# A change to a kernel

A Trainium2 kernel in Tile. Each change is traced through the code before it is run; then its result is given, and at the end why.

## The inputs

From the reference program:

~~~python
kernel_name = 'mk_macaron_d4_jaxref_r8_46a4c3'
~~~

The reference program's inputs, by name, type and shape:

~~~text
L0_attn_x: float32 [2, 1024, 128]
L0_attn_log_A: float32 [128]
L0_attn_B_w: float32 [128, 128]
L0_attn_B_b: float32 [128]
L0_attn_C_w: float32 [128, 128]
L0_attn_C_b: float32 [128]
L0_ffn_cn_w1: float32 [128, 128]
L0_ffn_cn_b1: float32 [128]
L0_ffn_cn_w2: float32 [128, 64]
L0_ffn_cn_b2: float32 [64]
L0_ffn_cn_w3: float32 [64, 32]
L0_ffn_cn_b3: float32 [32]
L0_ffn_cn_w4: float32 [32, 1]
L0_ffn_cn_b4: float32 [1]
L0_ffn_gc_w1: float32 [128, 64]
L0_ffn_gc_b1: float32 [64]
L0_ffn_gc_w2: float32 [64, 32]
L0_ffn_gc_b2: float32 [32]
L0_ffn_gc_w3: float32 [32, 1]
L0_ffn_gc_b3: float32 [1]
L0_ffn_adaptive_range: float32 [1]
L1_attn_Wq: float32 [128, 128]
L1_attn_bq: float32 [128]
L1_attn_Wk: float32 [128, 128]
L1_attn_bk: float32 [128]
L1_attn_Wv: float32 [128, 128]
L1_attn_bv: float32 [128]
L1_attn_Wo: float32 [128, 128]
L1_attn_bo: float32 [128]
L1_ffn_router_w: float32 [128, 8]
L1_ffn_up_w: float32 [7, 128, 512]
L1_ffn_gate_w: float32 [7, 128, 512]
L1_ffn_down_w: float32 [7, 512, 128]
L1_ffn_shared_up_w: float32 [128, 512]
L1_ffn_shared_gate_w: float32 [128, 512]
L1_ffn_shared_down_w: float32 [512, 128]
L2_attn_norm_w: float32 [128]
L2_attn_norm_b: float32 [128]
L2_attn_qkv_w: float32 [384, 128]
L2_attn_qkv_b: float32 [384]
L2_attn_proj_w: float32 [128, 128]
L2_attn_proj_b: float32 [128]
L2_ffn_w1_w: float32 [512, 128]
L2_ffn_w1_s: float32 [512]
L2_ffn_w2_w: float32 [512, 128]
L2_ffn_w2_s: float32 [512]
L2_ffn_h1_w: float32 [512, 512]
L2_ffn_h1_s: float32 [512]
L2_ffn_h2_w: float32 [512, 512]
L2_ffn_h2_s: float32 [512]
L2_ffn_w3_w: float32 [128, 512]
L2_ffn_w3_s: float32 [128]
L3_attn_norm1_w: float32 [128]
L3_attn_norm2_w: float32 [128]
L3_attn_g_wq: float32 [128, 128]
L3_attn_g_kv_down: float32 [128, 32]
L3_attn_g_k_up: float32 [32, 32]
L3_attn_g_v_up: float32 [32, 32]
L3_attn_g_wo: float32 [128, 128]
L3_attn_l_wq: float32 [128, 128]
L3_attn_l_wk: float32 [128, 32]
L3_attn_l_wv: float32 [128, 32]
L3_attn_l_wo: float32 [128, 128]
L3_ffn_Wg: float32 [128, 32]
L3_ffn_W1: float32 [32, 128, 64]
L3_ffn_W2: float32 [32, 64, 128]
L3_ffn_W3: float32 [32, 128, 64]
L3_ffn_Ws1: float32 [128, 128]
L3_ffn_Ws2: float32 [128, 128]
L3_ffn_Ws3: float32 [128, 128]
~~~

## The kernel

This version passes the check below. Parts that the changes do not touch are left out, as marked.

~~~python
from contextlib import ExitStack
import numpy as np
import concourse.bass as bass
import concourse.tile as tile
from concourse import bass_utils, mybir
from concourse.bass import ds, ts
F32 = mybir.dt.float32
F32R = mybir.dt.float32r
BF16 = mybir.dt.bfloat16
I32 = mybir.dt.int32
AF = mybir.ActivationFunctionType
ALU = mybir.AluOpType
# ... lines 13 to 15 left out
T = 2048
NT = 16
D = 128
# ... lines 19 to 25 stand in the diff
        self.at, self.parts, self.n = {}, [], 0
    def add(self, name, a):
        a = np.asarray(a)
        if a.ndim == 1:
            a = a[:, None]
        self.at[name] = (self.n, a.shape[0], a.shape[1])
        self.parts.append(a)
        self.n += a.shape[1]
    def array(self):
        out = np.zeros((128, self.n), np.float32)
        for (o, r, c), a in zip(self.at.values(), self.parts):
# ... lines 37 to 40 left out
def host_layout(i):
# ... lines 42 to 47 left out
    a.add("w1", f["L0_ffn_cn_w1"])
    a.add("w2", f["L0_ffn_cn_w2"])
    w3 = np.zeros((128, 64), np.float32)
    w3[:64, :32] = f["L0_ffn_cn_w3"]
    w3[64:, 32:] = f["L0_ffn_cn_w3"]
    a.add("w3", w3)
    w4 = np.zeros((64, 2, 128), np.float32)
# ... lines 55 to 135 left out
    for key, base in (("grope", 1000000.0), ("lrope", 10000.0)):
# ... lines 137 to 146 left out
    def hid(w):
        e = w.reshape(-1, w.shape[-2] // 128, 128, w.shape[-1])
# ... lines 149 to 153 left out
    extra["l2w"] = np.concatenate(
        [f["L2_ffn_w1_w"].T, f["L2_ffn_w2_w"].T]
        + [hid(np.ascontiguousarray(f[f"L2_ffn_{n}_w"].T)) for n in ("h1", "h2", "w3")],
# ... lines 157 to 160 left out
    w1, w3 = pairs(f["L3_ffn_W1"]), pairs(f["L3_ffn_W3"])
    w2 = f["L3_ffn_W2"].reshape(16, 2, 64, 128).transpose(2, 1, 0, 3).reshape(128, 2048)
    parts = [w[:, 512 * g : 512 * g + 512] for g in range(4) for w in (w1, w3, w2)]
# ... lines 164 to 166 left out
    arrays["x"] = f["L0_attn_x"].reshape(T, D)
    return arrays, {n: p.at for n, p in packs.items()}
class Net:
    def __init__(self, tc, ctx, ins, out, at):
        self.tc, self.nc, self.ctx, self.ins, self.out, self.at = tc, tc.nc, ctx, ins, out, at
        self.const = self.pool("const", 1)
# ... lines 173 to 178 stand in the diff
        pass
    def tp(self, name, bufs, **k):
        if k.get("space") is not DRAM:
            k["reuse_waits"] = "tile"
        return self.tc.tile_pool(name=name, bufs=bufs, **k)
    def pool(self, name, bufs, **k):
        return self.ctx.enter_context(self.tp(name, bufs, **k))
    def psum(self, shape=(128, 512), dt=F32, tag="ps", bufs=None):
        self.uid += 1
        bufs = self.ps_bufs if bufs is None else bufs
        return self.ps.tile(list(shape), dt, name=f"{tag}_{self.uid}", tag=tag, bufs=bufs)
    def t(self, pool, tag, shape, dt=F32, bufs=None):
        self.uid += 1
        k = {} if bufs is None else {"bufs": bufs}
        return pool.tile(list(shape), dt, name=f"{tag}_{self.uid}", tag=tag, **k)
    def load_pack(self, pool, name, engines=None):
        n = self.ins[name].shape[1]
        tl = pool.tile([128, n], F32, name="w_" + name, tag="w_" + name)
        self.nc.sync.dma_start(tl, self.ins[name])
        def get(key):
            o, r, c = self.at[name][key]
            return tl[:r, o : o + c]
        return get
    def setup(self):
        nc = self.nc
        self.X = self.const.tile([128, NT, D], F32, name="X")
        xv = self.ins["x"].rearrange("(t p) d -> p t d", p=128)
        for c in range(CH):
            nc.scalar.dma_start(self.X[:, 4 * c : 4 * c + 4, :], xv[:, 4 * c : 4 * c + 4, :])
        self.ident = self.const.tile([128, 128], F32, name="ident")
        nc.sync.dma_start(self.ident, self.ins["ident"])
    def finish(self):
# ... lines 211 to 243 stand in the diff
            self.nc.tensor.transpose(p[:, i * 128 : i * 128 + 128], src[:, i, :], self.ident)
        return p
    def ln_T(self, c):
        y = self.t(self.lnp, "ln_y", [128, 4, D])
        self.ln_tok(self.X[:, 4 * c : 4 * c + 4, :], 4, y)
        return self.transposes(y, 4)
    def l0_prep(self, c):
        nc = self.nc
        A = self.A = self.load_pack(c, "pa")
        hb = c.tile([128, 2], F32, name="l0_hb")
        nc.vector.tensor_scalar(hb[:, 0:1], A("b4"), 0.5, None, ALU.mult)
        nc.vector.tensor_scalar(hb[:, 1:2], A("gb3"), 0.5, None, ALU.mult)
        self.l0_hb = hb
        cc = c.tile([128, 2], F32, name="l0_c")
        nc.vector.scalar_tensor_tensor(cc[:, 0:1], A("range"), 0.3, A("sgn"), ALU.mult, ALU.mult)
        nc.vector.scalar_tensor_tensor(cc[:, 1:2], A("range"), 0.7, A("sgn"), ALU.mult, ALU.mult)
        self.l0_c = cc
        sg = c.tile([128, 1], F32, name="l0_sg")
        nc.vector.tensor_scalar(sg, A("sgn"), 0.1, None, ALU.mult)
        self.l0_sg = sg
        sa = c.tile([128, 1], F32, name="l0_sa")
        nc.scalar.activation(sa, A("logA"), AF.Tanh, scale=0.5)
# ... lines 266 to 396 stand in the diff
    def rush(self):
        while self.side is not None:
            self.tick()
    def weave(self, *its):
        its = list(its)
        while its:
            its = [it for it in its if next(it, self) is not self]
    def split(self, hi, lo, src, hi_eng, lo_eng):
        if hi_eng is self.nc.scalar:
            hi_eng.copy(hi, src)
        else:
            hi_eng.tensor_copy(hi, src)
        lo_eng.tensor_tensor(lo, src, hi.bitcast(F32), ALU.subtract)
    def mm3(self, out, wh, wl, xh, xl, start=True, stop=True):
        mm = self.nc.tensor.matmul
        mm(out, wh, xh, start=start, stop=False)
        mm(out, wh, xl, start=False, stop=False)
        mm(out, wl, xh, start=False, stop=stop)
    def l1_gates(self, side):
        nc = self.nc
        self.l1cx, self.l1up = ExitStack(), False
        P = self.l1cx.enter_context(self.tp("l1w", 1, side=side))
# ... lines 419 to 421 left out
        dp = self.l1cx.enter_context(self.tp("l1d", 1, space=DRAM))
        self.Y = dp.tile([T, D], F32, name="l1Y")
        self.R = [dp.tile([T + 128, D], F32, name=f"l1R{k}") for k in range(2)]
# ... lines 425 to 430 left out
        z = P.tile([128, 1, D], F32, name="l1z")
        nc.gpsimd.memset(z, 0.0)
        for e in (7, 0, 1, 2, 3, 4, 5, 6):
# ... lines 434 to 436 left out
            if e < 2:
                nc.sync.dma_start(self.R[e].rearrange("(t p) d -> p t d", p=128), z.to_broadcast([128, NT + 1, D]))
# ... lines 439 to 445 stand in the diff
        self.upH = P.tile([128, 8 * 512], F32R, name="upH")
        self.upL = P.tile([128, 8 * 512], F32R, name="upL")
# ... lines 448 to 451 left out
            self.nc.sync.dma_start(self.dn[:, s], self.ins["l1down"][:, s])
            yield
# ... lines 454 to 483 stand in the diff
        V = nc.vector
        if not self.l1cx:
            self.weave(self.l1_gates(self.rest))
        ups = iter(()) if self.l1up else self.l1_ups(self.rest)
        next(ups, None)
        if then:
            self.side = then()
        if self.hl is None:
            self.l1_heads(self.work)
        B = self.B
        with ExitStack() as cx:
            P1 = self.l1aP = cx.enter_context(self.tp("l1a", 1, side=self.work))
            P = cx.enter_context(self.tp("l1b", 2, side=self.work))
# ... lines 497 to 565 stand in the diff
                    pf[:, 0].unsqueeze(2).to_broadcast([128, NT, 128]),
# ... lines 567 to 586 stand in the diff
                        oo[:, t],
                        pt[:, t].rearrange("p a j -> p (a j)"),
                        start=(t == 0),
# ... lines 590 to 604 stand in the diff
                    end[0:1, 0:7].unsqueeze(1).to_broadcast([1, NB, 7]),
# ... lines 606 to 639 stand in the diff
                            hs[j][:, 128 * i : 128 * i + 128],
                            self.dn[:, 7 * 512 + 128 * j : 7 * 512 + 128 * j + 128],
                            start=(j == 0),
                            stop=(j == 3),
# ... lines 644 to 650 stand in the diff
                    out=gt,
                    out_offset=None,
# ... lines 653 to 655 left out
                tp = self.psum()
                nc.tensor.transpose(tp[:, 0:128], gt, self.ident)
                xh = self.t(P, "xh", [128, 128], F32R, bufs=4)
                xl = self.t(P, "xl", [128, 128], F32R, bufs=4)
                self.split(xh, xl, tp[:, 0:128], nc.scalar, nc.vector)
                return j, xh, xl
            def hidden(j, xh, xl):
                self.mark(f"blk{j}")
                r = nc.values_load(
                    state["bi"][0:1, j : j + 1],
                    engines=(mybir.EngineType.PE,),
# ... lines 667 to 674 left out
                sg = self.t(P, "sg", [128, 512])
                nc.scalar.activation(sg, g, AF.Silu)
                h = self.t(P, "hb", [128, 4, 128], bufs=4)
                V.tensor_tensor(h.rearrange("p a b -> p (a b)"), sg, u, ALU.mult)
                return j, r, h
            def turn(j, r, h):
                hp = self.transposes(h, 4)
                ht = self.t(P, "ht", [128, 512])
                nc.scalar.copy(ht, hp)
                return j, r, ht
            def result(j, r, ht):
# ... lines 686 to 695 left out
                nc.scalar.copy(os_, o[:, 0:128])
                nc.gpsimd.indirect_dma_start(
                    out=self.R[j % 2][:, :],
                    out_offset=bass.IndirectOffsetOnAxis(ap=state["dst"][:, j : j + 1], axis=0),
                    in_=os_,
# ... lines 701 to 718 stand in the diff
                    hid.append(hidden(*got.pop(0)))
                if ready:
                    result(*ready.pop(0))
                if j + 2 < NB:
                    got.append(fetch(j + 2))
                self.tick()
                if len(hid) > 1 or j >= NB:
                    ready.extend(turn(*a) for a in hid[:1])
# ... lines 727 to 737 stand in the diff
                V.tensor_tensor(rt[0], rt[0], rt[1], ALU.add)
# ... lines 739 to 744 stand in the diff
        self.work, self.rest = "right", "left"
        self.l1_ffn(lambda: self.l2_first("right"))
    def l1_keys(self):
        nc = self.nc
        self.akcx = ExitStack()
        P = self.akcx.enter_context(self.tp("ak", 1, side="right"))
# ... lines 751 to 755 left out
    def l1_attn(self):
        nc = self.nc
# ... lines 758 to 763 stand in the diff
            P1 = cx.enter_context(self.tp("aa1", 1, side="right"))
            self.side = self.l1_gates("left")
            self.tick()
            self.l1_heads("left")
            P = cx.enter_context(self.tp("aa2", 2, side="left"))
# ... lines 769 to 777 left out
            sg = P1.tile([128, 8, 2, 4, 32], F32, name="stg")
            sgR = sg.bitcast(F32R)
            Mt = P1.tile([128, 8, 4, 32], F32, name="Mt")
            MtR = Mt.bitcast(F32R)
            V.memset(sg, 0.0)
            V.memset(sg[:, :, 1, :, 24:26], 1.0)
            V.memset(Mt, 0.0)
            qks = {}
            def qkv(b):
# ... lines 787 to 789 left out
                for c in range(2):
                    yp = self.ln_T(2 * b + c)
# ... lines 792 to 877 left out
            def pass2(u):
# ... lines 879 to 882 left out
                for a in range(2):
                    av = self.psum(tag="av", bufs=AV)
                    end = 512 * a + 512
                    for kc in range(4 * a + 3, -1, -1):
# ... lines 887 to 889 left out
                        for j in range(4):
# ... lines 891 to 894 left out
                            if kc >= 4 * a:
                                nc.gpsimd.affine_select(
# ... lines 897 to 901 left out
                                    base=0,
# ... lines 903 to 935 left out
            heads = (v for c in range(2) for v in self.l1_head(c))
            at1 = at2 = 0
            ahead, last, done = (v for it in (q0, p0) for v in it), 0, 0
            while at2 < 8 * 144:
                if at1 < 8 * 144 and at1 - at2 < (30 if at2 < 40 else LAG):
                    u, at = at1 // 144, at1 % 144
# ... lines 942 to 967 left out
        self.akcx = None
    def attn_half(self, P, av, ot, g, eng):
        V = self.nc.vector
# ... lines 971 to 982 left out
    def proj_tok(self, P, o, t0, w, bias=None, X=None):
# ... lines 984 to 987 left out
        xs = (self.X if X is None else X)[:, t0 : t0 + 4, :]
# ... lines 989 to 995 left out
    def feat_out(self, P, yT, c, X=None):
        p = self.transposes(yT.rearrange("p (n f) -> p n f", f=128), 4)
        xs = (self.X if X is None else X)[:, 4 * c : 4 * c + 4, :].rearrange("p n f -> p (n f)")
        self.nc.vector.tensor_tensor(xs, xs, p, ALU.add)
    def load_split(self, P, name, at, n, step=512):
        nc = self.nc
        H = P.tile([128, n], F32R, name=f"{name}H{at}")
        L = P.tile([128, n], F32R, name=f"{name}L{at}")
        def steps():
# ... lines 1005 to 1013 left out
        self.l2cx = ExitStack()
        P = self.l2cx.enter_context(self.tp("l2w", 1, side=side))
        self.H = self.load_pack(P, "ph")
        self.E = self.load_pack(P, "pe")
# ... lines 1018 to 1022 left out
    def l2(self):
        nc = self.nc
        V, S = nc.vector, nc.scalar
        if not self.l2cx:
            self.weave(self.l2_first("right"))
        H = self.H
        with ExitStack() as cx:
            PW = cx.enter_context(self.tp("l2w2", 1, side="right"))
            *w2, side = self.load_split(PW, "l2w", 1024, 4096 + 512)
            route = self.l3_first("left")
# ... lines 1033 to 1040 left out
            def hl(src):
# ... lines 1042 to 1121 left out
        self.l2cx = None
    def l2_attn(self, P, b):
        nc, E = self.nc, self.E
        V, S = nc.vector, nc.scalar
        mm = nc.tensor.matmul
# ... lines 1127 to 1172 left out
        W = self.t(P, "W", [128, 128])
# ... lines 1174 to 1190 left out
        self.l3cx = ExitStack()
        P = self.l3P = self.l3cx.enter_context(self.tp("l3w", 1, side=side))
# ... lines 1193 to 1206 left out
        self.routed, self.w3 = {}, {}
# ... lines 1208 to 1211 left out
        H, L, steps = self.load_split(P, "l3w", 1536 * g, 3 * n)
        self.w3[g] = H, L, n
        return steps
    def l3_route(self, c, ps):
        nc, M, P = self.nc, self.M, self.l3P
        V, S = nc.vector, nc.scalar
        mm = nc.tensor.matmul
        cnt = self.cnt
        yt = self.t(P, "yt", [128, 4, D], bufs=1)
# ... lines 1221 to 1227 left out
        yh = self.t(P, "yh", [128, 512], F32R, bufs=2)
        yl = self.t(P, "yl", [128, 512], F32R, bufs=2)
# ... lines 1230 to 1235 left out
        def sm(tag, shape=(128, 4, 32), dt=F32):
# ... lines 1237 to 1245 left out
        sums = sm("sums", (128, 4))
# ... lines 1247 to 1288 left out
    def l3_ffn(self, then=iter(())):
        nc = self.nc
        V, S = nc.vector, nc.scalar
        mm = nc.tensor.matmul
        if not self.l3cx:
            self.weave(self.l3_first("left"))
        with ExitStack() as cx:
# ... lines 1296 to 1311 left out
            def hidden(c, e):
# ... lines 1313 to 1324 left out
                hl = self.t(P, "hl", [128, 512], F32R, bufs=3)
                self.split(hh, hl, h, S, nc.gpsimd)
                return c, e, hh, hl
            def result(c, e, hh, hl):
# ... lines 1329 to 1331 left out
                if e == 16:
                    yT = self.t(P, "yT", [128, 512], bufs=1)
                    S.activation(yT, acc[c], AF.Copy, scale=0.5)
                    self.feat_out(P, yT, c)
            def route(c):
                return self.l3_route(c, self.psum)
# ... lines 1338 to 1361 left out
        self.l3cx = None
    def l3_attn_first(self, side):
        nc = self.nc
        V = nc.vector
        self.nacx = ExitStack()
        P = self.naP = self.nacx.enter_context(self.tp("na0", 1, side=side))
        N = self.N = self.load_pack(P, "pn")
        self.sg = P.tile([128, 4, 5, 4, 32], F32, name="sg")
# ... lines 1370 to 1376 left out
        w1 = P.tile([128, 192], F32, name="nw1")
# ... lines 1378 to 1388 left out
    def l3_heads(self, n, b):
        nc, N, P, sg = self.nc, self.N, self.naP, self.sg
        V, S = nc.vector, nc.scalar
        mm = nc.tensor.matmul
        rope = N("lrope" if n else "grope").rearrange("p (t w d) -> p t w d", t=8, w=2)
        R, kp, vp, qs = self.nb[b]
        def tile(tag, shape):
            return self.t(P, tag, shape, bufs=1)
        for c in range(2):
# ... lines 1398 to 1401 left out
            st = self.t(self.st, "n_st", [128, 4, 6])
            mv = self.t(self.st, "n_mv", [128, 4, 2])
# ... lines 1404 to 1414 left out
            yp = self.transposes(a, 4)
# ... lines 1416 to 1447 left out
            sh, sr = (z.rearrange("p t j g d -> p t (j g) d") for z in (sg, sgR))
# ... lines 1449 to 1465 left out
    def l3_attn(self):
        nc = self.nc
        V, S = nc.vector, nc.scalar
        mm = nc.tensor.matmul
# ... lines 1470 to 1473 left out
        N = self.N
        with ExitStack() as cx:
# ... lines 1476 to 1490 left out
            def out(n, b, g, av, a):
                ot = ots[n, b]
                self.attn_half(P, av, ot[:, 4 * a : 4 * a + 4], g, V if n == 0 else S)
                if g == 3:
                    R = self.nb[b][0]
                    self.proj_tok(P, ot[:, 4 * a : 4 * a + 4, :], 4 * a, N("lo" if n else "go"), X=R)
                    if n:
                        t0 = 8 * b + 4 * a
                        xs = self.X[:, t0 : t0 + 4, :]
# ... lines 1500 to 1503 left out
            def whole(b, g):
                if g == 0:
                    ots[0, b] = self.t(P, "ot", [128, 8, 128])
                _, kp, _, qs = self.nb[b]
                for a in range(2):
                    av = self.psum(tag="av", bufs=AV)
                    end = 512 * a + 512
                    for kc in range(4 * a + 3, -1, -1):
# ... lines 1512 to 1514 left out
                        for j in range(4):
# ... lines 1516 to 1519 left out
                            if kc >= 4 * a:
                                nc.gpsimd.affine_select(
# ... lines 1522 to 1526 left out
                                    base=0,
# ... lines 1528 to 1539 left out
            def near(b, g):
                if g == 0:
                    ots[1, b] = self.t(P, "ot", [128, 8, 128])
                _, kp, _, qs = self.nb[b]
# ... lines 1544 to 1580 left out
            def beside(main, it, every):
                for k, _ in enumerate(main):
                    if k % every == every - 1:
                        next(it, None)
                    self.tick()
                for _ in it:
                    pass
# ... lines 1588 to 1598 left out
        self.nacx.close()
        self.nacx = None
STAGES = ["l0", "l1_ffn", "l1_attn", "l1_ffn2", "l2", "l3_ffn1", "l3_attn", "l3_ffn"]
def build(tc, ins, out, at, stages=None):
    with ExitStack() as ctx:
        net = Net(tc, ctx, ins, out, at)
        net.setup()
        for s in STAGES if stages is None else stages:
            with net.tp("ps", 1, space=PSUM) as net.ps:
# ... lines 1608 to 1614 stand in the diff
    import concourse.bacc as bacc
    from concourse.bass_utils import run_bass_kernel_spmd
    arrays, at = host_layout(inputs)
    nc = bacc.Bacc("TRN2", target_bir_lowering=False, num_devices=1)
    feeds, ins = {}, {}
    for name, a in arrays.items():
        a = np.ascontiguousarray(a)
        feeds[f"in_{name}_dram"] = a
        ins[name] = nc.dram_tensor(f"in_{name}_dram", a.shape, mybir.dt.from_np(a.dtype), kind="ExternalInput").ap()
    out = nc.dram_tensor("out_0_dram", (T, D), F32, kind="ExternalOutput").ap()
    with tile.TileContext(nc) as tc:
        build(tc, ins, out, at)
    r = run_bass_kernel_spmd(nc, [feeds], core_ids=[0])
    return r.results[0]["out_0_dram"].reshape(np.asarray(inputs["L0_attn_x"]).shape)
~~~

## The check

Each version is built for the chip and then run in the instruction-level simulator with its race detector on. The run must end, and the outputs must be finite and agree with the reference within bounds. A version can fail by a data race, a semaphore race, a deadlock, NaN or inf, wrong values, a read of memory that it has not written, or a refusal by the build. The simulator fills memory that was never written with NaN and refuses most reads of bytes that still belong to an earlier tile. Tile gives a tile its slot at its first write; tiles of one tag take their slots in the order in which the code first writes them, while other ready work may be reordered; a deadlock over slots is found when the kernel is built.

## Change 1, to the kernel above

~~~diff
--- before.py
+++ after.py
@@ -19,7 +19,8 @@
 CH = 4
 LN_EPS = 1e-5
 NB = 22
-LEAD = 3
+LATENCY = 127
+START = 7700, 7700, 11700, 13700
 GATES = 4
 class Pack:
     def __init__(self):
@@ -173,6 +174,7 @@
         self.st = self.pool("st", 4)
         self.lnp = self.pool("lnp", 1)
         self.uid = 0
+        self.pool_copy = False
         self.side = self.l1cx = self.l2cx = self.l3cx = self.nacx = self.hl = self.akcx = None
         self.work, self.rest = "left", "right"
     def mark(self, label):
@@ -211,33 +213,76 @@
         ov = self.out.rearrange("(t p) d -> p t d", p=128)
         for c in range(CH):
             self.nc.sync.dma_start(ov[:, 4 * c : 4 * c + 4, :], self.X[:, 4 * c : 4 * c + 4, :])
-    def rsqrt(self, v, n, eps, mul=1.0):
+    def rsqrt_steps(self, v, n, eps, mul=1.0):
         V = self.nc.vector
+        small = "V", 75 + n
         ve = self.t(self.st, "rs_v", [128, n])
-        V.tensor_scalar(ve, v, mul, eps, ALU.mult, ALU.add)
         y = self.t(self.st, "rs_y", [128, n])
         a = self.t(self.st, "rs_a", [128, n])
+        yield small
+        V.tensor_scalar(ve, v, mul, eps, ALU.mult, ALU.add)
+        yield small
         V.tensor_scalar(y.bitcast(I32), ve.bitcast(I32), -0.5, float(0x5F3759DF), ALU.mult, ALU.add)
+        yield small
         V.tensor_tensor(a, y, y, ALU.mult)
+        yield small
         V.tensor_tensor(a, a, ve, ALU.mult)
+        yield small
         V.scalar_tensor_tensor(a, a, -10.0 / 3.0, a, ALU.add, ALU.mult)
+        yield small
         V.scalar_tensor_tensor(y, a, 5.0, y, ALU.add, ALU.mult)
+        yield small
         V.scalar_tensor_tensor(a, y, 0.375 * 0.375, y, ALU.mult, ALU.mult)
+        yield small
         V.scalar_tensor_tensor(a, a, -0.5 * 0.375, ve, ALU.mult, ALU.mult)
+        yield small
         V.scalar_tensor_tensor(y, a, 1.5 * 0.375, y, ALU.add, ALU.mult)
         return y
-    def ln_tok(self, x, n, out, eng="dve"):
-        nc = self.nc
+    def all(self, steps):
+        while True:
+            try:
+                next(steps)
+            except StopIteration as e:
+                return e.value
+    def rsqrt(self, *a):
+        return self.all(self.rsqrt_steps(*a))
+    def ln_steps(self, x, n, out):
+        V = self.nc.vector
         st = self.t(self.st, "ln_st", [128, n, 6])
         mv = self.t(self.st, "ln_mv", [128, n, 2])
         for i in range(n):
-            nc.vector.bn_stats(st[:, i, :], x[:, i, :])
+            yield "V", 202, 0
+            V.bn_stats(st[:, i, :], x[:, i, :])
         for i in range(n):
-            nc.vector.bn_aggr(mv[:, i, :], st[:, i, :])
-        r = self.rsqrt(mv[:, :, 1], n, LN_EPS)
+            yield "V", 75, 0
+            V.bn_aggr(mv[:, i, :], st[:, i, :])
+        r = yield from self.rsqrt_steps(mv[:, :, 1], n, LN_EPS)
         for i in range(n):
-            e = {"pool": nc.gpsimd, "dve": nc.vector}[eng]
-            e.tensor_scalar(out[:, i, :], x[:, i, :], mv[:, i, 0:1], r[:, i : i + 1], ALU.subtract, ALU.mult)
+            yield "V", 256, 0
+            V.tensor_scalar(out[:, i, :], x[:, i, :], mv[:, i, 0:1], r[:, i : i + 1], ALU.subtract, ALU.mult)
+    def ln_tok(self, *a):
+        self.all(self.ln_steps(*a))
+    def timed(self, *streams, spare=()):
+        free, now = {}, 0
+        live = [[0, next(s, self), s, 0] for s in streams] + [[0, ("P", 0), s, 0] for s in spare]
+        while True:
+            for r in live:
+                while r[1] is None:
+                    r[0] = max(r[0], now)
+                    r[1] = next(r[2], self)
+                    if r[1] is None:
+                        break
+            live = [r for r in live if r[1] is not self]
+            if all(r[2] in spare for r in live):
+                return
+            at, _, i = min((max(r[0], free.get(r[1][0], 0)), r[3], i) for i, r in enumerate(live) if r[1] is not None)
+            r = live[i]
+            eng, took = r[1][:2]
+            now = at
+            free[eng] = at + took
+            r[0] = at + took + (LATENCY if len(r[1]) == 2 else 0)
+            r[3] += took
+            r[1] = next(r[2], self)
     def transposes(self, src, n):
         p = self.psum()
         for i in range(n):
@@ -266,131 +311,150 @@
         self.l0_af = c.tile([128, 512], F32, name="l0_af")
         nc.vector.memset(self.l0_af, 0.5)
         nc.vector.tensor_scalar(self.l0_af, self.l0_af, sa, 0.5, ALU.mult, ALU.add)
-    def l0_ffn(self, P, b):
+    def l0_turned(self, P, b, k, engine="A", sums=None):
+        c = 2 * b + k
+        ln = self.t(P, f"ln{c}", [128, 4, D])
+        yield from self.ln_steps(self.X[:, 4 * c : 4 * c + 4, :], 4, ln)
+        yield "P", 430
+        p = self.transposes(ln, 4)
+        y = self.t(P, f"cur{c}", [128, 512], bufs=2)
+        yield "A", 570
+        self.nc.scalar.activation(y, p, AF.Copy, accum_out=sums)
+        return y
+    def l0_ffn(self, P, b, k, sh):
         nc, A = self.nc, self.A
         mm = nc.tensor.matmul
         V, S = nc.vector, nc.scalar
-        K2 = range(2)
-        cur = {}
-        sums = self.t(self.st, "l0_sum", [128, 2])
-        ln = self.t(P, f"ln{b}", [128, 8, D], bufs=1)
-        self.ln_tok(self.X[:, 8 * b : 8 * b + 8, :], 8, ln)
-        yield
-        for k in K2:
-            yp = self.transposes(ln[:, 4 * k : 4 * k + 4, :], 4)
-            cur[k] = self.t(P, f"cur{b}", [128, 512], bufs=4)
-            S.activation(cur[k], yp, AF.Copy, accum_out=sums[:, k : k + 1])
-            yield
-        tot = self.t(self.st, "l0_tot", [128, 1])
-        V.tensor_tensor(tot, sums[:, 0:1], sums[:, 1:2], ALU.add)
-        ab = None
+        c = 2 * b + k
+        def tile(tag, shape):
+            return self.t(P, f"{tag}{c}", shape)
+        if "sums" not in sh:
+            sh["sums"] = self.t(self.st, "l0_sum", [128, 2])
+            sh["n"] = 0
+        cur = yield from self.l0_turned(P, b, k, sums=sh["sums"][:, k : k + 1])
+        sh["n"] += 1
         for cyc in range(3):
-            sw, h1, h2, h3, th = {}, {}, {}, {}, {}
-            for k in K2:
-                sw[k] = self.t(P, f"S{b}", [128, 512])
-                nc.sync.dma_start(sw[k][0:64, :], cur[k][64:128, :])
-                nc.sync.dma_start(sw[k][64:128, :], cur[k][0:64, :])
-                p = self.psum()
-                mm(p, A("w1"), cur[k], start=True, stop=True)
-                h1[k] = self.t(P, f"h1{b}", [128, 512])
-                S.activation(h1[k], p, AF.Gelu, bias=A("b1"))
-            if cyc == 0:
-                p = self.psum()
-                mm(p[:64, 0:1], A("gw1"), tot, start=True, stop=True)
+            sw = tile("S", [128, 512])
+            nc.sync.dma_start(sw[0:64, :], cur[64:128, :])
+            nc.sync.dma_start(sw[64:128, :], cur[0:64, :])
+            yield "P", 860
+            p = self.psum()
+            mm(p, A("w1"), cur, start=True, stop=True)
+            h1 = tile("h1", [128, 512])
+            yield "A", 570
+            S.activation(h1, p, AF.Gelu, bias=A("b1"))
+            if cyc == 0 and k == 1:
+                while sh["n"] < 2:
+                    yield None
+                yield "V", 75
+                tot = self.t(self.st, "l0_tot", [128, 1])
+                V.tensor_tensor(tot, sh["sums"][:, 0:1], sh["sums"][:, 1:2], ALU.add)
+                yield "P", 10
+                q = self.psum()
+                mm(q[:64, 0:1], A("gw1"), tot, start=True, stop=True)
                 g1 = self.t(self.st, "l0_g1", [64, 1])
-                S.activation(g1, p[:64, 0:1], AF.Gelu, bias=A("gb1"), scale=1.0 / 1024)
-            yield
-            for k in K2:
-                p = self.psum()
-                for j in range(2):
-                    mm(p[64 * j : 64 * j + 64, 0:256], A("w2"), h1[k][:, 256 * j : 256 * j + 256], start=True, stop=True)
-                h2[k] = self.t(P, f"h2{b}", [128, 256])
-                S.activation(h2[k], p[:, 0:256], AF.Gelu, bias=A("b2"))
-            if cyc == 0:
-                p = self.psum()
-                mm(p[:32, 0:1], A("gw2"), g1, start=True, stop=True)
+                yield "A", 150
+                S.activation(g1, q[:64, 0:1], AF.Gelu, bias=A("gb1"), scale=1.0 / 1024)
+            yield "P", 450
+            p = self.psum()
+            for j in range(2):
+                mm(p[64 * j : 64 * j + 64, 0:256], A("w2"), h1[:, 256 * j : 256 * j + 256], start=True, stop=True)
+            h2 = tile("h2", [128, 256])
+            yield "A", 360
+            S.activation(h2, p[:, 0:256], AF.Gelu, bias=A("b2"))
+            if cyc == 0 and k == 1:
+                yield "P", 10
+                q = self.psum()
+                mm(q[:32, 0:1], A("gw2"), g1, start=True, stop=True)
                 g2 = self.t(self.st, "l0_g2", [32, 1])
-                S.activation(g2, p[:32, 0:1], AF.Gelu, bias=A("gb2"))
-            yield
-            for k in K2:
-                p = self.psum()
-                mm(p[:64, 0:256], A("w3"), h2[k], start=True, stop=True)
-                h3[k] = self.t(P, f"h3{b}", [64, 256])
-                S.activation(h3[k], p[:64, 0:256], AF.Gelu, bias=A("b3"))
-            if cyc == 0:
-                p = self.psum()
-                mm(p[:, 0:1], A("gw3"), g2, start=True, stop=True)
+                yield "A", 150
+                S.activation(g2, q[:32, 0:1], AF.Gelu, bias=A("gb2"))
+            yield "P", 430
+            p = self.psum()
+            mm(p[:64, 0:256], A("w3"), h2, start=True, stop=True)
+            h3 = h1[:64, 0:256]
+            yield "A", 360
+            S.activation(h3, p[:64, 0:256], AF.Gelu, bias=A("b3"))
+            if cyc == 0 and k == 1:
+                yield "P", 10
+                q = self.psum()
+                mm(q[:, 0:1], A("gw3"), g2, start=True, stop=True)
                 g3 = self.t(self.st, "l0_g3", [128, 1])
-                S.activation(g3, p[:, 0:1], AF.Tanh, bias=self.l0_hb[:, 1:2], scale=0.5)
-                ab = self.t(self.st, "l0_ab", [128, 1])
-                V.scalar_tensor_tensor(ab, g3, self.l0_c[:, 1:2], self.l0_sg, ALU.mult, ALU.add)
-            yield
-            for k in K2:
-                p = self.psum()
-                for j in range(2):
-                    mm(p[:, 256 * j : 256 * j + 256], A("w4")[:, 128 * j : 128 * j + 128], h3[k], start=True, stop=True)
-                th[k] = self.t(P, f"th{b}", [128, 512])
-                S.activation(th[k], p, AF.Tanh, bias=self.l0_hb[:, 0:1], scale=0.5)
-                m = self.t(P, f"m{b}", [128, 512])
-                V.tensor_scalar(m, th[k], self.l0_c[:, 0:1], ab, ALU.mult, ALU.add)
-                V.tensor_tensor(m, m, sw[k], ALU.mult)
-                new = self.t(P, f"cur{b}", [128, 512], bufs=4)
-                V.tensor_tensor(new, m, cur[k], ALU.add)
-                cur[k] = new
-            yield
-        for k in K2:
-            self.half_out(cur[k], 2 * b + k)
-            yield
-    def half_out(self, yT, c):
-        p = self.transposes(yT.rearrange("p (n f) -> p n f", f=128), 4)
+                yield "A", 150
+                S.activation(g3, q[:, 0:1], AF.Tanh, bias=self.l0_hb[:, 1:2], scale=0.5)
+                yield "V", 75
+                sh["ab"] = self.t(self.st, "l0_ab", [128, 1])
+                V.scalar_tensor_tensor(sh["ab"], g3, self.l0_c[:, 1:2], self.l0_sg, ALU.mult, ALU.add)
+            yield "P", 860
+            p = self.psum()
+            for j in range(2):
+                mm(p[:, 256 * j : 256 * j + 256], A("w4")[:, 128 * j : 128 * j + 128], h3, start=True, stop=True)
+            th = tile("th", [128, 512])
+            yield "A", 570
+            S.activation(th, p, AF.Tanh, bias=self.l0_hb[:, 0:1], scale=0.5)
+            while "ab" not in sh:
+                yield None
+            base = tile("ln", [128, 4, D]).rearrange("p t d -> p (t d)")
+            nc.gpsimd.scalar_tensor_tensor(base, sw, sh["ab"], cur, ALU.mult, ALU.add)
+            yield "V", 660
+            V.scalar_tensor_tensor(th, th, self.l0_c[:, 0:1], sw, ALU.mult, ALU.mult)
+            cur = self.t(P, f"cur{c}", [128, 512], bufs=2)
+            yield "V", 600
+            V.tensor_tensor(cur, th, base, ALU.add)
+        yield "P", 430
+        p = self.transposes(cur.rearrange("p (n f) -> p n f", f=128), 4)
         xs = self.X[:, 4 * c : 4 * c + 4, :].rearrange("p n f -> p (n f)")
-        self.nc.vector.scalar_tensor_tensor(xs, p, 0.5, xs, ALU.mult, ALU.add)
-    def l0_attn(self, P, b):
+        yield "V", 600
+        V.scalar_tensor_tensor(xs, p, 0.5, xs, ALU.mult, ALU.add)
+    def l0_attn(self, P, b, k, sh):
         nc, A = self.nc, self.A
         mm = nc.tensor.matmul
-        prev = None
-        bxs = []
-        ln = self.t(P, f"ln{b}", [128, 8, D], bufs=1)
-        self.ln_tok(self.X[:, 8 * b : 8 * b + 8, :], 8, ln)
-        yield
-        for k in range(2):
-            yp = self.transposes(ln[:, 4 * k : 4 * k + 4, :], 4)
-            y = self.t(P, f"h1{b}", [128, 512])
-            nc.scalar.copy(y, yp)
-            xs = self.X[:, 8 * b + 4 * k : 8 * b + 4 * k + 4, :]
-            nc.gpsimd.tensor_tensor(xs, xs, A("Cb").unsqueeze(1).to_broadcast([128, 4, 128]), ALU.add)
-            p = self.psum()
-            mm(p, A("BwT"), y, start=True, stop=True)
-            bx = self.t(P, f"th{b}", [128, 512])
-            nc.scalar.activation(bx, p, AF.Identity, bias=A("Bb"))
-            bxs.append(bx)
-            yield
-        for k in range(2):
-            c = 2 * b + k
-            h = self.t(P, f"S{b}", [128, 512])
-            nc.vector.tensor_tensor_scan(
-                h, self.l0_af, bxs[k], 0.0 if prev is None else prev[:, 511:512], ALU.mult, ALU.add
-            )
-            prev = h
-            q = self.psum()
-            for i in range(4):
-                mm(q[:, 128 * i : 128 * i + 128], h[:, 128 * i : 128 * i + 128], A("CwT"), start=True, stop=True)
-            xs = self.X[:, 4 * c : 4 * c + 4, :].rearrange("p n f -> p (n f)")
-            nc.vector.tensor_tensor(xs, xs, q, ALU.add)
-            yield
+        c = 2 * b + k
+        y = yield from self.l0_turned(P, b, k)
+        xs = self.X[:, 4 * c : 4 * c + 4, :]
+        nc.gpsimd.tensor_tensor(xs, xs, A("Cb").unsqueeze(1).to_broadcast([128, 4, 128]), ALU.add)
+        yield "P", 860
+        p = self.psum()
+        mm(p, A("BwT"), y, start=True, stop=True)
+        bx = self.t(P, f"th{c}", [128, 512])
+        yield "A", 570
+        nc.scalar.activation(bx, p, AF.Identity, bias=A("Bb"))
+        while k and "h" not in sh:
+            yield None
+        yield "V", 1100
+        h = self.t(P, f"S{c}", [128, 512])
+        nc.vector.tensor_tensor_scan(h, self.l0_af, bx, sh["h"][:, 511:512] if k else 0.0, ALU.mult, ALU.add)
+        sh["h"] = h
+        yield "P", 860
+        q = self.psum()
+        for i in range(4):
+            mm(q[:, 128 * i : 128 * i + 128], h[:, 128 * i : 128 * i + 128], A("CwT"), start=True, stop=True)
+        xs = xs.rearrange("p n f -> p (n f)")
+        yield "V", 600
+        nc.vector.tensor_tensor(xs, xs, q, ALU.add)
     def l0(self):
         self.l1_keys()
+        self.pool_copy = True
         pre = self.l1_loads("right")
-        with self.tp("l0w", 1) as W, self.tp("l0", 2) as P:
+        next(pre)
+        self.l1_heads("left", CH)
+        with self.tp("l0w", 1) as W, self.tp("l0", 1) as P:
             self.l0_prep(W)
-            def batch(b):
-                yield from self.l0_ffn(P, b)
-                yield from self.l0_attn(P, b)
-                yield from self.l0_ffn(P, b)
-            b0 = batch(0)
-            for _ in range(LEAD):
-                next(b0)
-            self.weave(b0, batch(1), pre)
+            sh = [[{} for _ in range(3)] for _ in range(2)]
+            def chunk(b, k):
+                yield f"D{b}{k}", START[2 * b + k]
+                yield from self.l0_ffn(P, b, k, sh[b][0])
+                yield from self.l0_attn(P, b, k, sh[b][1])
+                yield from self.l0_ffn(P, b, k, sh[b][2])
+                c = 2 * b + k
+                tiles = self.t(P, f"ln{c}", [128, 4, D]), self.t(P, f"cur{c}", [128, 512], bufs=2)
+                yield from self.l1_head(c, tiles)
+            def loads():
+                for _ in pre:
+                    yield "D", 5000
+            E = mybir.EngineType
+            with self.tc.manual_schedule(engines={E.PE, E.Activation, E.DVE}):
+                self.timed(loads(), *(chunk(b, k) for b in range(2) for k in range(2)))
     def tick(self):
         if self.side is not None and next(self.side, self) is self:
             self.side = None
@@ -439,7 +503,7 @@
     def l1_piece(self, P, src, h, l, s):
         w = self.t(P, "ld", [128, 512], bufs=2)
         self.nc.sync.dma_start(w, self.ins[src][:, s])
-        self.split(h[:, s], l[:, s], w, self.nc.scalar, self.nc.gpsimd)
+        self.split(h[:, s], l[:, s], w, self.nc.gpsimd if self.pool_copy else self.nc.scalar, self.nc.gpsimd)
     def l1_ups(self, side):
         self.l1up = True
         P = self.l1cx.enter_context(self.tp("l1w2", 1, side=side))
@@ -454,30 +518,33 @@
     def l1_loads(self, side):
         yield from self.l1_gates(side)
         yield from self.l1_ups(side)
-    def l1_heads(self, side):
+    def l1_heads(self, side, keep=2):
         P = self.l1hP = self.l1cx.enter_context(self.tp("l1h", 1, side=side))
         self.lgs = P.tile([128, NT, 8], F32, name="lgs")
-        self.hl = {}
-    def l1_head(self, c):
+        self.hl, self.l1keep = {}, keep
+    def l1_head(self, c, tiles=None):
         nc, P = self.nc, self.l1hP
-        y = self.t(P, "y", [128, 4, D], bufs=1)
-        self.ln_tok(self.X[:, 4 * c : 4 * c + 4, :], 4, y)
+        y, yt = tiles or (self.t(P, "y", [128, 4, D], bufs=1), self.t(P, "yt", [128, 512], bufs=1))
+        yield from self.ln_steps(self.X[:, 4 * c : 4 * c + 4, :], 4, y)
         nc.sync.dma_start(self.Y[512 * c : 512 * c + 512, :].rearrange("(t p) d -> p t d", p=128), y)
-        yield
+        yield "P", 430
         p = self.transposes(y, 4)
-        yt = self.t(P, "yt", [128, 512], bufs=1)
+        yield "A", 480
         nc.scalar.copy(yt, p)
-        Q = P if c < 2 else self.l1aP
+        Q = P if c < self.l1keep else self.l1aP
         yh = Q.tile([128, 512], F32R, name=f"yh{c}")
         yl = Q.tile([128, 512], F32R, name=f"yl{c}")
-        self.split(yh, yl, yt, nc.scalar, nc.vector)
-        yield
+        yield "A", 520
+        nc.scalar.copy(yh, yt)
+        yield "P", 110
         lg = self.psum()
         for i in range(4):
             nc.tensor.matmul(lg[:, 8 * i : 8 * i + 8], yt[:, 128 * i : 128 * i + 128], self.B("rw"), start=True, stop=True)
+        yield "V", 110
         nc.vector.tensor_copy(self.lgs[:, 4 * c : 4 * c + 4, :].rearrange("p t e -> p (t e)"), lg[:, 0:32])
+        yield "V", 600
+        nc.vector.tensor_tensor(yl, yt, yh.bitcast(F32), ALU.subtract)
         self.hl[c] = yh, yl
-        yield
     def l1_ffn(self, then=None):
         nc = self.nc
         mm = nc.tensor.matmul
@@ -497,69 +564,91 @@
             hl = self.hl
             state = {}
             def route():
+                while len(hl) < CH:
+                    yield None
                 l3 = self.lgs
                 mx = P1.tile([128, NT], F32, name="mx")
+                yield "V", 200
                 V.tensor_reduce(mx, l3, AX.X, ALU.max)
                 sh = P1.tile([128, NT, 8], F32, name="sh")
+                yield "V", 200
                 V.tensor_tensor(sh, l3, mx.unsqueeze(2).to_broadcast([128, NT, 8]), ALU.subtract)
                 oh = P1.tile([128, NT, 8], F32, name="oh")
+                yield "V", 200
                 V.tensor_scalar(oh, sh, 0.0, None, ALU.is_equal)
-                yield
                 im8 = B("im8").unsqueeze(1).to_broadcast([128, NT, 8])
+                yield "V", 200
                 V.tensor_tensor(oh, oh, im8, ALU.mult)
                 ix = P1.tile([128, NT], F32, name="ix")
+                yield "V", 200
                 V.tensor_reduce(ix, oh, AX.X, ALU.min)
+                yield "V", 200
                 V.tensor_tensor(oh, im8, ix.unsqueeze(2).to_broadcast([128, NT, 8]), ALU.is_equal)
-                yield
                 ob = P1.tile([128, NT, 8], BF16, name="ob")
+                yield "V", 200
                 V.tensor_copy(ob, oh)
                 obf = ob.rearrange("p t e -> p (t e)")
                 pre = self.psum()
+                yield "P", 55
                 mm(pre[:, 0:128], self.ltri, obf, start=True, stop=True)
                 tot = self.psum()
+                yield "P", 55
                 mm(tot[:, 0:128], self.ones, obf, start=True, stop=True)
-                yield
                 tt = P1.tile([128, 8, NT], F32, name="tt")
+                yield "V", 200
                 V.tensor_copy(tt, tot[:, 0:128].rearrange("p (t e) -> p e t", e=8))
                 inc = P1.tile([128, 8, NT], F32, name="inc")
+                yield "V", 200
                 V.tensor_tensor_scan(
                     inc.rearrange("p e t -> p (e t)"), B("seg"), tt.rearrange("p e t -> p (e t)"), 0.0, ALU.mult, ALU.add
                 )
                 cmp = P1.tile([128, 8, NT], F32, name="cmp")
+                yield "V", 200
                 V.tensor_tensor(
                     cmp,
                     inc[:, :, NT - 1 : NT].to_broadcast([128, 8, NT]),
                     B("j128").unsqueeze(1).to_broadcast([128, 8, NT]),
                     ALU.is_gt,
                 )
-                yield
                 nb = P1.tile([128, 8], F32, name="nb")
+                yield "V", 200
                 V.tensor_reduce(nb, cmp, AX.X, ALU.add)
                 end = P1.tile([128, 8], F32, name="end")
+                yield "V", 200
                 V.tensor_tensor_scan(end, self.one8, nb, 0.0, ALU.mult, ALU.add)
                 st = P1.tile([128, 8], F32, name="st")
+                yield "V", 200
                 V.tensor_tensor(st, end, nb, ALU.subtract)
+                yield "V", 200
                 V.tensor_scalar(st, st, 128.0, None, ALU.mult)
+                yield "V", 200
                 V.tensor_tensor(inc, inc, tt, ALU.subtract)
+                yield "V", 200
                 V.tensor_tensor(inc, inc, st.unsqueeze(2).to_broadcast([128, 8, NT]), ALU.add)
-                yield
                 pb = P1.tile([128, NT, 8], F32, name="pb_")
+                yield "V", 200
                 V.tensor_tensor(
                     pb, pre[:, 0:128].rearrange("p (t e) -> p t e", e=8), inc.rearrange("p e t -> p t e"), ALU.add
                 )
+                yield "V", 200
                 V.tensor_tensor(pb, pb, oh, ALU.mult)
                 pos = P1.tile([128, NT], F32, name="pos")
+                yield "V", 200
                 V.tensor_reduce(pos, pb[:, :, 0:7], AX.X, ALU.add)
+                yield "V", 200
                 V.scalar_tensor_tensor(pos, oh[:, :, 7], 1.0e5, pos, ALU.mult, ALU.add)
-                yield
                 pi = P1.tile([128, 2, NT], I32, name="pi")
+                yield "V", 200
                 V.tensor_copy(pi[:, 0], pos)
+                yield "V", 200
                 V.tensor_scalar(pi[:, 1], pi[:, 0], 7, None, ALU.arith_shift_right)
+                yield "V", 200
                 V.tensor_scalar(pi[:, 0], pi[:, 0], 127, None, ALU.bitwise_and)
                 pf = P1.tile([128, 2, NT], F32, name="pf")
+                yield "V", 200
                 V.tensor_copy(pf, pi)
-                yield
                 oo = P1.tile([128, NT, 128], BF16, name="oo")
+                yield "V", 200
                 V.tensor_tensor(
                     oo,
                     B("iota").unsqueeze(1).to_broadcast([128, NT, 128]),
@@ -567,20 +656,22 @@
                     ALU.is_equal,
                 )
                 eq = P1.tile([128, NT, NB], F32, name="eq")
+                yield "V", 200
                 V.tensor_tensor(
                     eq,
                     B("iota")[:, 0:NB].unsqueeze(1).to_broadcast([128, NT, NB]),
                     pf[:, 1].unsqueeze(2).to_broadcast([128, NT, NB]),
                     ALU.is_equal,
                 )
-                yield
                 pt = P1.tile([128, NT, 2, NB], BF16, name="pt")
+                yield "V", 200
                 V.tensor_scalar(pt[:, :, 0], eq, B("row"), None, ALU.mult)
+                yield "V", 200
                 V.tensor_tensor(
                     pt[:, :, 1], eq, B("iota")[:, 1 : NT + 1].unsqueeze(2).to_broadcast([128, NT, NB]), ALU.mult
                 )
-                yield
                 ip = self.psum()
+                yield "P", 320
                 for t in range(NT):
                     mm(
                         ip[:, 0 : 2 * NB],
@@ -590,15 +681,21 @@
                         stop=(t == NT - 1),
                     )
                 inv = P1.tile([128, NB], F32, name="inv")
+                yield "V", 200
                 V.tensor_scalar(inv, ip[:, NB : 2 * NB], 128.0, None, ALU.mult)
+                yield "V", 200
                 V.tensor_tensor(inv, inv, ip[:, 0:NB], ALU.add)
                 src = P1.tile([128, NB], I32, name="src")
+                yield "V", 200
                 V.tensor_scalar(src, inv, -128.0, 0.0, ALU.add, ALU.max)
                 dst = P1.tile([128, NB], F32, name="dst")
+                yield "V", 200
                 V.tensor_scalar(dst, inv, 0.0, B("spare"), ALU.is_equal, ALU.mult)
                 dsi = P1.tile([128, NB], I32, name="dsi")
+                yield "V", 200
                 V.scalar_tensor_tensor(dsi, inv, -128.0, dst, ALU.add, ALU.add)
                 be = P1.tile([1, NB, 7], F32, name="be")
+                yield "V", 200
                 V.tensor_tensor(
                     be,
                     B("iota")[0:1, 0:NB].unsqueeze(2).to_broadcast([1, NB, 7]),
@@ -606,34 +703,41 @@
                     ALU.is_ge,
                 )
                 bs = P1.tile([1, NB], F32, name="bs")
+                yield "V", 200
                 V.tensor_reduce(bs, be, AX.X, ALU.add)
                 bi = P1.tile([1, NB], I32, name="bi")
+                yield "V", 200
                 V.tensor_scalar(bi, bs, 6.0, 512.0, ALU.min, ALU.mult)
-                yield
                 ex = P1.tile([128, NT, 8], F32, name="ex")
+                yield "A", 200
                 nc.scalar.activation(ex, sh, AF.Exp)
                 sc = P1.tile([128, NT], F32, name="sc")
+                yield "V", 200
                 V.tensor_reduce(sc, ex, AX.X, ALU.add)
+                yield "V", 200
                 V.reciprocal(sc, sc)
                 state.update(dst=dsi, src=src, bi=bi, sc=sc)
-                yield
             def shared(c):
+                while c not in hl:
+                    yield None
                 yh, yl = hl[c]
                 hs = []
                 for j in range(4):
                     w = slice(7 * 512 + 128 * j, 7 * 512 + 128 * j + 128)
+                    yield "P", 650
                     g = self.psum()
                     self.mm3(g, self.gtH[:, w], self.gtL[:, w], yh, yl)
+                    sg = self.t(P, "sg", [128, 512])
+                    nc.scalar.activation(sg, g, AF.Silu)
+                    yield "P", 650
                     u = self.psum()
                     self.mm3(u, self.upH[:, w], self.upL[:, w], yh, yl)
-                    sg = self.t(P, "sg", [128, 512])
-                    nc.scalar.activation(sg, g, AF.Silu)
                     h = self.t(P, "h", [128, 512], bufs=5)
                     V.tensor_tensor(h, sg, u, ALU.mult)
                     hs.append(h)
-                    yield
                 q = self.psum()
                 for i in range(4):
+                    yield "P", 860
                     for j in range(4):
                         mm(
                             q[:, 128 * i : 128 * i + 128],
@@ -644,7 +748,6 @@
                         )
                 xs = self.X[:, 4 * c : 4 * c + 4, :].rearrange("p n f -> p (n f)")
                 V.scalar_tensor_tensor(xs, q, 0.5, xs, ALU.mult, ALU.add)
-                yield
             def fetch(j):
                 gt = self.t(P, "gt", [128, 128], bufs=4)
                 nc.gpsimd.indirect_dma_start(
@@ -701,18 +804,11 @@
                     in_offset=None,
                 )
             every = (v for c in range(CH) for v in shared(c))
-            started = bool(hl)
-            for c in [c for c in range(CH) if c not in hl]:
-                for _ in self.l1_head(c):
-                    if started:
-                        next(every)
-                    next(ups, None)
-                started = True
-            for _ in route():
-                next(every, None)
-                next(ups, None)
-            for _ in ups:
-                pass
+            def loads():
+                for _ in ups:
+                    yield "D", 3000
+            heads = [self.l1_head(c) for c in range(CH) if c not in hl]
+            self.timed(loads(), *heads, route(), spare=(every,))
             got, hid, ready = [fetch(0), fetch(1)], [], []
             for j in range(NB + 2):
                 if j < NB:
@@ -727,11 +823,9 @@
                     del hid[:1]
             for a in ready:
                 result(*a)
-            for _ in every:
-                pass
             sc = state["sc"]
-            for c in range(CH):
-                rt = self.t(P, "hb", [128, 4, D], bufs=4), self.t(P, "h", [128, 512], bufs=5).rearrange("p (t d) -> p t d", t=4)
+            def combine(c):
+                rt = [self.t(P, "hb", [128, 4, D], bufs=4) for _ in range(2)]
                 for k in range(2):
                     rows = self.R[k][512 * c : 512 * c + 512, :]
                     (nc.scalar if k else nc.sync).dma_start(rt[k], rows.rearrange("(t p) d -> p t d", p=128))
@@ -739,6 +833,12 @@
                 for t in range(4):
                     n = 4 * c + t
                     V.scalar_tensor_tensor(self.X[:, n, :], rt[0][:, t, :], sc[:, n : n + 1], self.X[:, n, :], ALU.mult, ALU.add)
+            for c in range(2):
+                combine(c)
+            for _ in every:
+                pass
+            for c in range(2, CH):
+                combine(c)
         self.l1cx.close()
         self.l1cx = self.hl = None
     def l1_ffn2(self):
@@ -758,6 +858,7 @@
         mm = nc.tensor.matmul
         V, S = nc.vector, nc.scalar
         S1, S2, AV, PT, LAG = 3, 3, 1, 9, 116
+        self.pool_copy = False
         with ExitStack() as cx:
             if not self.akcx:
                 self.l1_keys()
@@ -1608,7 +1709,7 @@
                 net.ps_bufs = {"l1_attn": 1, "l2": 5, "l3_ffn": 3, "l3_ffn1": 3, "l3_attn": 2}.get(s, 8)
                 getattr(net, s)()
         net.finish()
-        for cx in (net.nacx, net.akcx, net.l1cx, net.l2cx, net.l3cx):
+        for cx in (net.nacx, net.l1cx, net.akcx, net.l2cx, net.l3cx):
             if cx:
                 cx.close()
 def kernel(**inputs):
~~~

### Trace

1. The hunks, in order.
 - `LEAD` goes; `LATENCY` and `START` (four values) arrive.
 - `pool_copy` flag is added.
 - `rsqrt` and `ln_tok` become generators with wrappers; the `eng` argument goes; `timed` is added.
 - `l0_turned`, `l0_ffn`, `l0_attn`, `l0` work per chunk c, with tags `ln{c}`, `cur{c}` (2 slots), `S{c}`, `h1{c}`, `h2{c}`, `th{c}` in a 1-slot pool, under `manual_schedule` for PE, Activation and DVE.
 - `l1_piece` may copy on GpSimd.
 - `l1_heads` gets `keep`; `l1_head` gets `tiles` and more yields.
 - `route`, `shared` and the driver in `l1_ffn` are re-yielded; the last loop becomes `combine`.
 - `l1_attn` clears the flag; the last close loop swaps `akcx` and `l1cx`.

2. `rsqrt_steps` and `ln_steps`. The instructions are the old ones in the old order. The three `rs_*` tags and `ln_st`, `ln_mv` have 4 slots in `st`. Four chunk streams run, each inside at most one layer norm, so at most four sets are live. For a fifth set to be first written, some chunk must have finished its previous one. No wait on a later instruction follows. Whether an unprinted line still passes `eng=` cannot be read; every printed call passes three arguments.

3. `timed`. Can `min(...)` meet an empty list? In `l0` chunk k=0 yields None at `while "ab" not in sh`, but chunk k=1 of the batch writes `sh["ab"]` in its own cycle 0. Chunk k=1 waits on `sh["n"] < 2`, which chunk k=0 raises before its first cycle. In attention, k=1 waits for `sh["h"]`, set by k=0 without waiting. In `l1_ffn`, `route` waits for `len(hl) == 4` while the heads stream runs, or `hl` is full already. Something is always runnable. A spare stream is left paused at a yield, and `for _ in every` drains it later, so no work is lost.

4. Arithmetic of `l0_ffn`. The old form is (th*c0 + ab)*sw + cur. The new one writes `base` = sw*ab + cur, then `th` = th*c0*sw, then their sum. These are equal. `base` runs on GpSimd with all operands in SBUF ([128,512] and a [128,1] scalar), so no PSUM rule is touched.

5. `h3 = h1[:64, 0:256]` overwrites `h1`. The w2 matmuls read `h1` into p, `h2` is made from it, w3 reads `h2`, and only then does the activation write `h3`. The w4 matmuls read 64 partitions of it, matching `w4`'s 64 rows. The tile's own dependency also covers the overwrite.

6. One-slot tags, chunk 0. `ln0`: the layer norm is read by the transposes; `base` of cycle 0 comes after; the add into `cur` reads it; `base` of cycle 1 follows. `cur0`, two slots: turned, cycle 0's, cycle 1's (taking turned's slot, whose readers w1, both swap DMAs and `base` are traced earlier). `th0`: activation, in-place product, add, next. All readers are traced before the next first write.

7. The exception is `S{c}` in attention. Chunk 1's scan reads `sh["h"][:, 511:512]`, a tile under tag `S0` with one slot; chunk 0's next `sw` is also `S0`. Can the DMA into `sw` wait for a scan standing behind an ordered instruction that needs that `sw`? After its scan chunk 0 has a 860 matmul group, a 600 add, four bn_stats, four aggregations, nine rsqrt steps, four normalisations, transposes and a 570 copy before it even traces the DMAs. Chunks 0 and 1 share START 7700 and are resynchronised by `ab`; chunks 2 and 3 differ by 2000 and are resynchronised too, since chunk 2 cannot pass cycle 0 before chunk 3's gate. The scan is therefore traced thousands of nanoseconds of model time before the first Vector use of the new `sw`. Closed by that ordering.

8. PSUM in `l0`: `ps` has 8 slots. Each stream consumes its p before writing the next (`q` is written only after `S.activation(h1, p, ...)`). At most four tiles are open, and the loads use none. With PE, Activation and DVE in trace order, a ninth write waits for a reader traced earlier.

9. Gate state: `l0_sum`, `l0_tot`, `l0_g1..3`, `l0_ab` have 4 slots, with two batches times two ffn passes, so four tiles in all. `sums` columns 0 and 1 are both written before `tot`, by the `sh["n"]` count.

10. Pools. `next(pre)` opens `l1w` on the right above `ak`, and `l1d` in DRAM; `l1h` opens on the left before `l0w` and `l0`, which close first. `l1w2` lands on the right. `l1cx` closes in reverse (`l1w2`, `l1h`, `l1w`), leaving `ak`. The swapped final loop agrees with that order.

11. Space. Old `l0`: per batch 4+8+4+4+2+2+4+4 = 32 KiB, 64 in all. New: per chunk 2+4+2+2+1+2 = 13, 52 in all, plus `l1h` 16.5 for four `yh`/`yl` pairs and `lgs`. Growth is about 4.5 KiB at that point. In the first `l1_ffn` the head tiles shrink, since `y` and `yt` are borrowed from `l0`. The full total cannot be formed from the printed lines.

12. `l1_head` in `l0`: `tiles` are fresh `ln{c}` and `cur{c}` tiles; `keep=CH` sends all `yh`, `yl` to `l1h`, which outlives `l0`. In `l1_ffn2` heads 2 and 3 run together while `y` and `yt` have one slot: head 3's first write waits for head 2's transposes and DMA, traced later. There is no manual order there, and head 2's transposes and DMA need nothing of head 3, so they go ahead.

13. `l1_attn` has `ps_bufs` 1 and now other work may write `ps` between a head's transposes and its copy. That copy depends only on p and `yt`, so p is freed without the newcomer. How often the unprinted lines step `heads` is unknown; a head not in `hl` is made again by `l1_ffn`.

14. `shared`, `route`, `combine`. `shared(c)` waits for `c in hl`, set after `yl`. The route's instructions are the old ones. `combine` takes two `hb` tiles of four, and X additions commute; Tile orders them.

15. `pool_copy`: the fp32 load `w` and `h` are in SBUF, legal for GpSimd; `lo` subtracts whatever `hi` holds.

16. Weighing: the riskiest new access is chunk 1's scan on chunk 0's one-slot `S0` tile under a fixed engine order; the synchronisation through `ab` and the long layer norm before the next `sw` close it. Left open are the total space and the unprinted callers. The forecast is a pass.

Verdict before the run: it passes the check (chance of passing: 76 in 100).

### Result

The version was refused by the build.

~~~text
ValueError: I-372: Engine Pool is invalid for TensorScalarPtr instruction. Must be DVE. A scalar_tensor_tensor runs only on the Vector engine (DVE), and the compiler refuses the program. Use nc.vector.scalar_tensor_tensor
  line 457, in l0: self.timed(loads(), *(chunk(b, k) for b in range(2) for k in range(2)))
  line 272, in timed: r[1] = next(r[2], self)
  line 446, in chunk: yield from self.l0_ffn(P, b, k, sh[b][0])
  line 398, in l0_ffn: nc.gpsimd.scalar_tensor_tensor(base, sw, sh["ab"], cur, ALU.mult, ALU.add)
~~~

## Trying a fix

The message says that engine Pool is invalid for the instruction behind `scalar_tensor_tensor`, which runs only on DVE. Its line 398 in `l0_ffn` is `nc.gpsimd.scalar_tensor_tensor(base, sw, sh["ab"], cur, ALU.mult, ALU.add)`, added by the change. It is refused at the first cycle that reaches it, through `chunk` and `timed`. Step 4 looked at operand placement and PSUM, not at whether GpSimd has the fused form. A repair that keeps the change's aim has to form `sw * ab + cur` before the Vector add, and still off the Vector queue. Two GpSimd `tensor_tensor` calls do this, with `ab` broadcast along the free dimension; `l0_attn` already puts a broadcast `tensor_tensor` on that engine. A GpSimd `tensor_scalar` with a pointer scalar might meet the same `TensorScalarPtr` rule. No other printed `scalar_tensor_tensor` goes to GpSimd.

~~~diff
--- before.py
+++ after.py
@@ -396,5 +396,6 @@
                 yield None
             base = tile("ln", [128, 4, D]).rearrange("p t d -> p (t d)")
-            nc.gpsimd.scalar_tensor_tensor(base, sw, sh["ab"], cur, ALU.mult, ALU.add)
+            nc.gpsimd.tensor_tensor(base, sw, sh["ab"].to_broadcast([128, 512]), ALU.mult)
+            nc.gpsimd.tensor_tensor(base, base, cur, ALU.add)
             yield "V", 660
             V.scalar_tensor_tensor(th, th, self.l0_c[:, 0:1], sw, ALU.mult, ALU.mult)
~~~

Both new calls are plain two-input operations on SBUF operands, and together they give the same product and sum. No tile or slot is added, and Tile orders the second call after the first through `base`. GpSimd is outside the manual schedule, so its extra instruction fixes no new order. What the refusal may have hidden weighs more: the space total, the one-slot `S0` tile read by the second chunk's scan, and unprinted callers of `rsqrt`, `ln_tok` and `l1_head`. A pass is more likely than not. Chance of passing: 71 in 100.

The patched version passed the check.

The run confirms that two GpSimd `tensor_tensor` calls build and give right values; on a chip the patched version was not run. The patch cures the fault for the check and keeps `base` off the Vector queue. It gives up only the fused form, at the price of one more GpSimd instruction.

## Why change 1 failed

The rule that decides is the builder's own, given in its message: a `scalar_tensor_tensor` belongs to the Vector engine. Before the change, the old `l0_ffn` issued the scale and shift of `th`, the multiply by `sw` and the add of `cur` all on `V`, so these lines kept the rule.

On a chip. The build refuses this version, so no program exists and nothing reaches a chip.

The trace in hindsight. Step 4 went wrong where it took for granted that `base` runs on GpSimd; its arithmetic and its point about PSUM hold. It closed with "all operands in SBUF ([128,512] and a [128,1] scalar), so no PSUM rule is touched". That tests where the operands lie, not whether the engine has the instruction.

The printed code gave a hint. The printed GpSimd calls are of other kinds, such as `memset`, `tensor_tensor` and `affine_select`. The hint alone proves nothing, since the refusal rests on the builder's rule.

Step 16 then ranked the one-slot `S0` tile as the riskiest access and never listed the engine check, and its forecast of a pass was false. The patched version passed with the other changed parts unaltered, so no second fault showed in that check.

To carry over. When a change moves an instruction to another engine, check that this engine accepts that very instruction, as well as that it can reach the operands. A `scalar_tensor_tensor` is refused on every engine but the Vector engine, while two separate `tensor_tensor` calls built on GpSimd.
